# A change to a kernel

A Trainium2 kernel in raw Bass. Each change is traced through the code before it is run; then its result is given, and at the end why.

## The inputs

From the reference program:

~~~python
kernel_name = 'mk_gnn_preln_d1_gnn_r32_abf1c4'
~~~

The reference program's inputs, by name, type and shape:

~~~text
x: float32 [3125, 160]
src: int32 [53125]
dst: int32 [53125]
edge_attr_3: float32 [53125, 3]
edge_attr_64: float32 [53125, 64]
L0_gnn_W_skip0: float32 [64, 96]
L0_gnn_W_skip1: float32 [32, 32]
L0_gnn_W_nl0: float32 [64, 64]
L0_gnn_W_nl1: float32 [32, 32]
L0_gnn_W_fc1: float32 [64, 64]
L0_gnn_W_fc2: float32 [64, 224]
L0_gnn_W_out_s: float32 [96, 96]
L0_gnn_W_out_v: float32 [128, 32]
~~~

## The kernel

This version passes the check below. Parts that the changes do not touch are left out, as marked.

~~~python
from contextlib import ExitStack
import numpy as np
import concourse.bass as bass
from concourse import mybir
ALU = mybir.AluOpType
ACT = mybir.ActivationFunctionType
AXX = mybir.AxisListType.X
F32 = mybir.dt.float32
I32 = mybir.dt.int32
P = 128
N = 3125
E = 53125
S, V = 64, 32
F = S + 3 * V
FE = 64
NT = -(-N // P)
NPAD = NT * P
TILES = 416
HALF = TILES // 2
J = 4
GROUPS = TILES // J
BLOCKS = GROUPS // 2
UNROLL = 4
RING = 8
ROWS_RING = 16
GE = J * P
SO = S + V
M = SO + 3 * V
TABLE_ROWS = NPAD + P
DOT, SC, VE, CR, G_END = 0, V, V + S, V + S + 3 * V, V + S + 6 * V
E_W1, E_V, E_END = V + S, V + 2 * S, V + 2 * S + 6 * V
CHUNKS = ((0, E_W1), (E_W1, E_V + 2 * V), (E_V + 2 * V, E_END))
ROWS = tuple(b - a for a, b in CHUNKS)
Q = M
OUTS = M + V
CH = 5
EPS = 1e-5
W_FC1 = 0
W_FC2 = W_FC1 + P
W_MA = W_FC2 + 2 * S + 3 * V
W_MB = W_MA + SO
W_MC = W_MB + 3 * V
W_NS = W_MC + 3 * V
W_NV = W_NS + SO + S
W_ID = W_NV + 6 * V
W_LT = W_ID + P
W_DUMP = W_LT + P
W_END = W_DUMP + 1
NFC2 = 2 * S + 3 * V
STEPS = NT // CH
SCALES = ((0, 1), (1, 3), (3, 5))
LAST = [slice(a, min(a + n, NT)) for a, n in ((0, 5), (5, 5), (10, 5), (15, 5), (20, 3), (23, 2))]
TABLES = 3
BY_DVE = 3
ZR = 7
ZERO_RUNS = [(a, min(a + ZR, TABLE_ROWS // P)) for a in range(0, TABLE_ROWS // P, ZR)]
EARLY_GROUPS = 2
AHEAD = 7
SKEW = 3
LOOP = RING // 2
ROWS_LOOP = ROWS_RING // 2
WARM_UP = 2
PEEL = 2
TAIL = 4
PER_BLOCK = [len(range(t, 2 * J, TABLES)) for t in range(TABLES)]
DRAIN = BLOCKS - AHEAD
def table_of(b, p):
    turn = 2 * (b - DRAIN) if isinstance(b, int) and b > DRAIN else 0
    return (p + turn) % TABLES
def scattered(t, b, p):
    if isinstance(b, int) and b > DRAIN:
        return PER_BLOCK[t] * DRAIN + sum(table_of(k, q) == t for k in range(DRAIN, b + 1)
                                          for q in range(2 * J if k < b else p))
    return PER_BLOCK[t] * b + sum(q % TABLES == t for q in range(p))
def last_place(t):
    return max(p for p in range(2 * J) if table_of(BLOCKS - 1, p) == t)
ORDER = tuple(sorted(range(TABLES), key=last_place))
def tile_pairs(c):
    tt = LAST[c]
    return [slice(a, min(a + 2, tt.stop)) for a in range(tt.start, tt.stop, 2)]
PAIRED = [(c, p) for c in range(BY_DVE, len(LAST)) for p in tile_pairs(c)]
def valid(k, n):
    return not isinstance(k, int) or 0 <= k < n
def build_program(nc, x, wpack, edge_t, nodes_to, nodes_from, nodes_row, edge_vec, out):
    table = nc.dram_tensor("node_table", [NPAD, F], F32, kind="Internal").ap()
    sums = [nc.dram_tensor(f"sums_{j}", [TABLE_ROWS, M], F32, kind="Internal").ap() for j in range(TABLES)]
    with ExitStack() as ctx:
        def sb(name, shape, dt=F32):
            return ctx.enter_context(nc.sbuf_tensor(name, shape, dt))
        def ps(name, shape):
            return ctx.enter_context(nc.psum_tensor(name, shape, F32))
        def sem(name):
            return ctx.enter_context(nc.semaphore(name))
        w = sb("w", [P, W_END])
        ident = w[:, W_ID:W_ID + P]
        lower = w[:, W_LT:W_LT + P]
        x_sb = sb("x_sb", [P, NT, F])
        turn_space = sb("turn_space", [P, NT * F + NT * 2 * P])
        h_sb = turn_space[:, 0:NT * F].rearrange("p (t f) -> p t f", t=NT)
        spare = sb("spare", [P, max(NT * (S + M + 3 * V), UNROLL * J * (G_END + M))])
        node_out = spare[:, 0:NT * (S + M + 3 * V)].rearrange("p (t f) -> p t f", t=NT)
        bn = sb("bn", [P, NT, 6])
        mean_var = sb("mean_var", [P, NT, 2])
        node_std = sb("node_std", [P, 5, NT])
        eps = sb("eps", [P, 2])
        hT = turn_space[:, NT * F:].rearrange("p (t a n) -> p t a n", t=NT, a=2)
        zeros = sb("zeros", [P, ZR, M])
        rhat = sb("rhat", [P, TILES, 5])
        ef = sb("ef", [P, 2, GE])
# ... lines 110 to 113 left out
        rows_0 = sb("rows_0", [P, UNROLL, J, G_END])
# ... lines 115 to 125 left out
        before = sb("before", [P, 2, J, P])
# ... lines 127 to 132 left out
        vec = msg[:, :, :, :].rearrange("p k j f -> p (k j f)")[:, 0:3 * TILES].rearrange("p (t i) -> p t i", i=3)
        vlen = to_add_0[:, :, :, :].rearrange("p u j m -> p (u j m)")[:, 0:5 * TILES].rearrange("p (k t) -> p k t", k=5)
        hid_ps = ps("hid_ps", [P, GE])
        w_ps = [ps(f"w_ps{k}", [P, GE]) for k in range(2)]
        t_ps = [ps(f"t_ps{k}", [P, GE]) for k in range(2)]
        o_ps = [ps(f"o_ps{k}", [P, GE]) for k in range(2)]
        d_ps = ps("d_ps", [P, GE])
        w_in, vec_in = sem("w_in"), sem("vec_in")
        x_in = [sem(f"x_in{c}") for c in range(STEPS)]
        zero_set, zeroed, scaled = sem("zero_set"), sem("zeroed"), sem("scaled")
        eps_set, stats_ready, std_ready, rstd_ready, centered = (
            sem(n) for n in ("eps_set", "stats_ready", "std_ready", "rstd_ready", "centered"))
        small = sem("small")
        turned, turned_sb, projected, rows_ready, table_out, skip_out = (
            sem(n) for n in ("turned", "turned_sb", "projected", "rows_ready", "table_out", "skip_out"))
        sq_ready, len_ready, rhat_ready = (
            sem(n) for n in ("sq_ready", "len_ready", "rhat_ready"))
        features_in = [sem(f"features_in{k}") for k in range(2)]
        from_in = [sem(f"from_in{k}") for k in range(2)]
# ... lines 152 to 165 left out
        half_ready, total_ready, gate_ready, gated, out_ready, stored = (
            sem(n) for n in ("half_ready", "total_ready", "gate_ready", "gated", "out_ready", "stored"))
        x_d = x.rearrange("(p t) f -> p t f", t=NT)
        out_d = out.rearrange("(p t) f -> p t f", t=NT)
        table_d = table.rearrange("(p t) f -> p t f", t=NT)
        sums_d = [s[0:NPAD, :].rearrange("(p t) m -> p t m", t=NT) for s in sums]
        size = TABLES * CH * M
        part = [flat[:, k * size:(k + 1) * size].rearrange("p (j t m) -> p j t m", j=TABLES, t=CH)
                for flat, k in ((turn_space, 0), (turn_space, 1), (turn_space, 2), (spare, 0), (spare, 1), (spare, 2))]
        gates = to_add_0[:, :, :, :].rearrange("p u j m -> p (u j m)")[:, 0:NT * SO].rearrange("p (t s) -> p t s", s=SO)
        def landed(b, u, j):
            p = u % 2 * J + j
            t = table_of(b, p)
            return t, 16 * scattered(t, b, p + 1)
        def step_of(c):
            return slice(c * CH, (c + 1) * CH)
        block = ctx.enter_context(nc.Block())
        @block.sync
        def _(sp):
            for c in range(STEPS):
                sp.dma_start(x_sb[:, step_of(c), :], x_d[:, step_of(c), :]).then_inc(x_in[c], 16)
                if c == 0:
                    sp.dma_start(w[:], wpack).then_inc(w_in, 16)
                if c == 1:
                    sp.dma_start(vec, edge_vec).then_inc(vec_in, 16)
            sp.dma_start(to_idx[:], nodes_to).then_inc(to_in, 16)
            def load_features(b, par):
                if valid(b - 2, BLOCKS):
                    sp.wait_ge(fc1_done, b - 1)
                sp.dma_start(ef[:, par, :], edge_t[:, bass.ds(b * GE, GE)]).then_inc(features_in[par], 16)
            def load_from(b, par):
                if valid(b - 2, BLOCKS):
                    sp.wait_ge(idx_ready, 2 * b - 2)
                sp.dma_start(from_col[:, par, :], nodes_from[:, bass.ds(b * 2 * J, 2 * J)]).then_inc(from_in[par], 16)
                sp.dma_start(from_row[:, par, :],
                             nodes_row[:, bass.ds(b * 2 * GE, 2 * GE)].partition_broadcast(P)
                             ).then_inc(from_in[par], 16)
            for b in range(2):
                load_features(b, b)
            load_from(0, 0)
            sp.wait_ge(zero_set, 1)
            def clear(t, runs=ZERO_RUNS):
                for a, e in runs:
                    sp.dma_start(sums[t].rearrange("(p t) m -> p t m", p=P)[:, a:e, :],
                                 zeros[:, 0:e - a, :]).then_inc(zeroed, 16)
            clear(1)
            sp.dma_start(sums[0][NPAD:TABLE_ROWS, :], zeros[:, 0, :]).then_inc(zeroed, 16)
            for c in range(STEPS):
                sp.wait_ge(rows_ready, (c + 1) * CH)
                sp.dma_start(table_d[:, step_of(c), :], node_out[:, step_of(c), SO:SO + F]).then_inc(table_out, 16)
                clear(2, ZERO_RUNS[c:c + 1])
                sp.dma_start(sums_d[0][:, step_of(c), 0:SO], node_out[:, step_of(c), 0:SO]).then_inc(skip_out, 16)
                sp.dma_start(sums_d[0][:, step_of(c), SO:M], node_out[:, step_of(c), SO + F:]).then_inc(skip_out, 16)
            for b in range(LOOP):
                load_from(b + 1, (b + 1) % 2)
                load_features(b + 2, b % 2)
# ... lines 222 to 230 left out
            def load_sums(c, j, landed_in):
                n = LAST[c].stop - LAST[c].start
                sp.dma_start(part[c][:, j, 0:n], sums_d[j][:, LAST[c], :]).then_inc(landed_in[c], 16)
            first, second, last = ORDER
            for j in (first, second):
                sp.wait_ge(added[j], 16 * scattered(j, BLOCKS - 1, 2 * J))
                for c in range(BY_DVE):
                    load_sums(c, j, pairs_in)
            sp.wait_ge(added[last], 16 * scattered(last, BLOCKS - 1, 2 * J))
            for c in range(BY_DVE):
                load_sums(c, last, tables_in)
            for c in range(BY_DVE, len(LAST)):
                for j in ORDER:
                    load_sums(c, j, tables_in)
            for c, tt in enumerate(LAST):
                sp.wait_ge(out_ready, c + 1)
                sp.dma_start(out_d[:, tt, :], x_sb[:, tt, :]).then_inc(stored, 16)
            sp.wait_ge(stored, 16 * len(LAST))
        @block.gpsimd
        def _(pool):
            nc.gpsimd.memset(zeros[:], 0.0).then_inc(zero_set, 1)
            pool.wait_ge(vec_in, 16)
            for i in range(3):
                ins = nc.gpsimd.tensor_tensor(vlen[:, 2 + i, :], vec[:, :, i], vec[:, :, i], ALU.mult)
            ins.then_inc(sq_ready, 1)
            pool.wait_ge(sq_ready, 1)
            nc.gpsimd.tensor_tensor(vlen[:, 2, :], vlen[:, 2, :], vlen[:, 3, :], ALU.add).then_inc(sq_ready, 1)
            pool.wait_ge(sq_ready, 2)
            nc.gpsimd.tensor_tensor(vlen[:, 0, :], vlen[:, 2, :], vlen[:, 4, :], ALU.add).then_inc(sq_ready, 1)
            def gathers(b, v):
                for h in range(2):
                    if valid(b - ROWS_LOOP, BLOCKS):
                        pool.wait_ge(prod_ready, 4 * (b - ROWS_LOOP) + 2 * h + 2)
                    elif b == 0 and h == 0:
                        pool.wait_ge(table_out, 16 * STEPS)
                    elif b == UNROLL // 2 and h == 0:
                        pool.wait_ge(skip_out, 16 * 2 * STEPS)
                    for j in range(J):
                        pool.indirect_dma_start(
                            rows[2 * v + h][:, j, SC:CR], None, table,
                            bass.IndirectOffsetOnAxis(ap=to_idx[:, (2 * b + h) * J + j:(2 * b + h) * J + j + 1], axis=0),
                        ).then_inc(gathered[2 * v + h], 16)
            def scatters(b, v):
                for h in range(2):
                    pool.wait_ge(idx_ready, 2 * b + h + 1)
                    for j in range(J):
                        p = h * J + j
                        t = table_of(b, p)
                        if j % 2 == 0:
                            pool.wait_ge(sums_ready, 4 * b + 2 * h + 1 + j // 2)
                        if scattered(t, b, p) == 0:
                            pool.wait_ge(zeroed, 16 * (2 * len(ZERO_RUNS) + 1))
                        else:
                            pool.wait_ge(added[t], 16 * scattered(t, b, p))
                        pool.indirect_dma_start(
                            sums[t], bass.IndirectOffsetOnAxis(ap=add_idx[:, 2 * v + h, j:j + 1], axis=0),
                            to_add[2 * v + h][:, j, :], None, compute_op=ALU.add,
                        ).then_inc(added[t], 16)
            pool.wait_ge(to_in, 16)
            for b in range(AHEAD):
                gathers(b, b % ROWS_LOOP)
            for b in range(BLOCKS):
                if b + AHEAD < BLOCKS:
                    gathers(b + AHEAD, (b + AHEAD) % ROWS_LOOP)
                scatters(b, b % LOOP)
        @block.tensor
        def _(pe):
            pe.wait_ge(w_in, 16)
            for _ in range(WARM_UP):
                nc.tensor.matmul(d_ps[:], ident, w[:, 0:GE], start=True, stop=True)
            def turn_node(t):
                if t % CH == 0:
                    pe.wait_ge(centered, t // CH + 1)
                if t >= 2:
                    pe.wait_ge(turned_sb, t - 1)
                nc.tensor.transpose(t_ps[t % 2][0:3 * V, 0:P], h_sb[:, t, 0:3 * V], ident)
                nc.tensor.transpose(t_ps[t % 2][0:3 * V, P:2 * P], h_sb[:, t, S:F], ident).then_inc(turned, 1)
            def project_node(t):
                op = (o_ps + w_ps)[t % 4]
                pe.wait_ge(turned_sb, t + 1)
                if t >= 4:
                    pe.wait_ge(rows_ready, t - 3)
                nc.tensor.matmul(op[:, 0:SO + S], hT[0:S, t, 0, :], w[0:S, W_NS:W_NS + SO + S],
                                 start=True, stop=False, skip_group_check=True)
                nc.tensor.matmul(op[:, SO + S:SO + S + 6 * V], hT[0:3 * V, t, 1, :], w[0:3 * V, W_NV:W_NV + 6 * V],
                                 start=False, stop=True, skip_group_check=True).then_inc(projected, 1)
            turn_node(0)
            for t in range(NT):
                if t + 1 < NT:
                    turn_node(t + 1)
                project_node(t)
            def fc1(b, par, i):
                if not valid(b, BLOCKS):
                    return
                pe.wait_ge(features_in[par], 16 * (i + 1))
                if valid(b - 1, BLOCKS):
                    pe.wait_ge(hid_ready, b)
                nc.tensor.matmul(hid_ps[:], w[:, W_FC1:W_FC1 + P], ef[:, par, :],
                                 start=True, stop=True).then_inc(fc1_done, 1)
            def fc2(g, u, b):
                if not valid(g, GROUPS):
                    return
                par, h = u // 2, u % 2
                if h == 0:
                    pe.wait_ge(hid_ready, b + 1)
                if isinstance(g, int) and g == 0:
                    pe.wait_ge(rows_ready, NT)
                if valid(g - 1, GROUPS):
                    pe.wait_ge(prod_ready, 2 * g)
                for q in range(2):
                    cols = slice((2 * h + q) * P, (2 * h + q + 1) * P)
                    for m in range(2):
# ... lines 343 to 346 left out
                        if q == 1:
                            ins.then_inc(fc2_done, 1)
            def turn(g, u, c):
                if not valid(g, GROUPS):
                    return
                if c == 0:
                    pe.wait_ge(prod_ready, 2 * g + 2)
                if valid(g - 1, GROUPS) or c == 2:
                    pe.wait_ge(pT_ready, 3 * g + c - 1)
# ... lines 356 to 409 left out
            for k, (c, tt) in enumerate(PAIRED):
                n, a = tt.stop - tt.start, tt.start - LAST[c].start
                if a == 0:
                    pe.wait_ge(tables_in[c], 16 * TABLES)
                for j in range(TABLES):
                    ins = nc.tensor.matmul((w_ps + t_ps + o_ps)[k][:, 0:n * M], ident,
                                           part[c][:, j, a:a + n, :].rearrange("p t m -> p (t m)"),
                                           start=(j == 0), stop=(j == TABLES - 1), skip_group_check=True)
                ins.then_inc(pair_summed, 1)
        @block.scalar
        def _(act):
            act.wait_ge(eps_set, 1)
            nc.scalar.activation(eps[:, 1:2], eps[:, 0:1], ACT.Sqrt)
            def deviation(n):
                first, end = SCALES[n]
                tt = slice(first * CH, end * CH)
                act.wait_ge(stats_ready, end)
                nc.scalar.activation(node_std[:, 0, tt], mean_var[:, tt, 1], ACT.Sqrt,
                                     bias=eps[:, 0:1]).then_inc(std_ready, 1)
            def copy_node(t):
                act.wait_ge(turned, t + 1)
                nc.scalar.activation(hT[0:3 * V, t, :, :],
                                     t_ps[t % 2][0:3 * V, 0:2 * P].rearrange("p (a b) -> p a b", a=2),
                                     ACT.Copy).then_inc(turned_sb, 1)
            def copy_products(t):
                act.wait_ge(projected, t + 1)
                nc.scalar.activation(node_out[:, t, :], (o_ps + w_ps)[t % 4][:, 0:SO + S + 6 * V], ACT.Copy,
                                     scale=node_std[:, 1, t:t + 1]).then_inc(rows_ready, 1)
            deviation(0)
            for t in range(NT + 1):
                if t < NT:
                    copy_node(t)
                if t == NT // 2:
                    act.wait_ge(sq_ready, 3)
                    nc.scalar.activation(vlen[:, 1, :], vlen[:, 0, :], ACT.Sqrt).then_inc(len_ready, 1)
                for n, (first, end) in enumerate(SCALES):
                    if n > 0 and t == first * CH - 1:
                        deviation(n)
                    if t == first * CH + 1:
                        act.wait_ge(rstd_ready, n + 1)
                if t >= 1:
                    copy_products(t - 1)
            def hidden(b, par):
                if not valid(b, BLOCKS):
                    return
                act.wait_ge(fc1_done, b + 1)
                if valid(b - 2, BLOCKS):
                    act.wait_ge(fc2_done, 4 * b - 4)
                nc.scalar.activation(hid[:, par, :], hid_ps[:], ACT.Relu).then_inc(hid_ready, 1)
            def copy_turned(g, u, c):
                if not valid(g, GROUPS):
                    return
                act.wait_ge(prod_turned, 3 * g + c + 1)
                if valid(g - 2, GROUPS):
                    act.wait_ge(out_done, 2 * g - 2)
                nc.scalar.activation(pT[c][u % 2][:], t_ps[(3 * u + c) % 2][0:ROWS[c], :],
                                     ACT.Copy).then_inc(pT_ready, 1)
# ... lines 467 to 507 left out
            def gate(c, tt):
                nc.scalar.activation(gates[:, tt, :], part[c][:, 0, 0:tt.stop - tt.start, 0:SO],
                                     ACT.Sigmoid).then_inc(gate_ready, 1)
# ... lines 511 to 513 left out
            for k, (c, tt) in enumerate(PAIRED):
                n, a = tt.stop - tt.start, tt.start - LAST[c].start
                act.wait_ge(pair_summed, k + 1)
                nc.scalar.activation(part[c][:, 0, a:a + n, :].rearrange("p t m -> p (t m)"),
                                     (w_ps + t_ps + o_ps)[k][:, 0:n * M], ACT.Copy).then_inc(pair_copied, 1)
                if tt.stop == LAST[c].stop:
                    act.wait_ge(pair_copied, k + 1)
                    gate(c, LAST[c])
        @block.vector
        def _(dve):
            nc.vector.memset(eps[:, 0:1], EPS).then_inc(eps_set, 1)
            def statistics(c):
                dve.wait_ge(x_in[c], 16)
                for t in range(c * CH, (c + 1) * CH):
                    ins = nc.vector.bn_stats(bn[:, t, :], x_sb[:, t, :])
                ins.then_inc(small, 1)
                dve.wait_ge(small, small_at(1))
                for t in range(c * CH, (c + 1) * CH):
                    ins = nc.vector.bn_aggr(mean_var[:, t, :], bn[:, t, :])
                ins.then_inc(stats_ready, 1)
            count = [0]
            def small_at(n):
                count[0] += n
                return count[0]
            def refined(root, square, inv, t0, add):
                nc.vector.reciprocal(inv, root).then_inc(small, 1)
                dve.wait_ge(small, small_at(1))
                nc.vector.scalar_tensor_tensor(t0, square, add, inv, ALU.add, ALU.mult).then_inc(small, 1)
                dve.wait_ge(small, small_at(1))
                nc.vector.tensor_tensor(t0, t0, inv, ALU.mult).then_inc(small, 1)
                dve.wait_ge(small, small_at(1))
                nc.vector.tensor_scalar(t0, t0, -0.5, 1.5, ALU.mult, ALU.add).then_inc(small, 1)
                dve.wait_ge(small, small_at(1))
                return nc.vector.tensor_tensor(inv, inv, t0, ALU.mult)
            def center(c):
                dve.wait_ge(stats_ready, c + 1)
                for t in range(c * CH, (c + 1) * CH):
                    ins = nc.vector.tensor_scalar(h_sb[:, t, :], x_sb[:, t, :], mean_var[:, t, 0:1], 0.0,
                                                  ALU.subtract, ALU.max)
                ins.then_inc(centered, 1)
            def inverse(n):
                dve.wait_ge(std_ready, n + 1)
                tt = slice(SCALES[n][0] * CH, SCALES[n][1] * CH)
                refined(node_std[:, 0, tt], mean_var[:, tt, 1], node_std[:, 1, tt], node_std[:, 3, tt],
                        EPS).then_inc(rstd_ready, 1)
            for c in range(STEPS):
                statistics(c)
                center(c)
                for n, (first, end) in enumerate(SCALES):
                    if c + 1 == end:
                        inverse(n)
            dve.wait_ge(len_ready, 1)
            refined(vlen[:, 1, :], vlen[:, 0, :], vlen[:, 3, :], vlen[:, 2, :], 0.0).then_inc(small, 1)
            dve.wait_ge(small, small_at(1))
            for a, n in ((0, 3), (3, 2)):
                ins = nc.vector.tensor_tensor(rhat[:, :, a:a + n], vec[:, :, 0:n],
                                              vlen[:, 3, :].unsqueeze(2).broadcast_to([P, TILES, n]), ALU.mult)
            ins.then_inc(rhat_ready, 1)
            dve.wait_ge(w_in, 16)
            for r0 in range(0, P, V):
                for wc, n, scale in ((W_MA, SO, 1.0), (W_MB, 3 * V, 3 ** 0.5 if r0 < S else 1.0),
                                     (W_MC, 3 * V, 1.0 if r0 < V else 1.5 ** 0.5)):
                    if wc == W_MA and r0 >= SO:
                        continue
                    ins = nc.vector.tensor_scalar(w[r0:r0 + V, wc:wc + n], w[r0:r0 + V, wc:wc + n],
                                                  scale / 32.0, None, ALU.mult)
            ins.then_inc(scaled, 1)
            dve.wait_ge(scaled, 1)
            dve.wait_ge(rhat_ready, 1)
            def vecs(ap, n):
                return ap.rearrange("p j (i k) -> p j i k", i=n)
            def unit(g, a, n):
                return rhat[:, bass.ds(g * J, J), a:a + n].unsqueeze(3).broadcast_to([P, J, n, V])
            def cross_products(g, u, i):
                if not valid(g, GROUPS):
                    return
                dve.wait_ge(gathered[u], 16 * J * (i + 1))
                if valid(g - 1, GROUPS):
                    dve.wait_ge(crossed, g)
                for dst, i0, n, v0, r0 in ((0, 0, 2, 1, 2), (0, 2, 1, 0, 1), (1, 0, 1, 2, 1), (1, 1, 2, 0, 2),
                                           (2, 0, 3, 0, 0)):
                    ins = nc.vector.tensor_tensor(
                        vecs(crs[:, dst, :, i0 * V:(i0 + n) * V], n),
                        vecs(rows[u][:, :, VE + v0 * V:VE + (v0 + n) * V], n),
                        unit(g, r0, n), ALU.mult)
                ins.then_inc(products, 1)
            def cross_sums(g, u):
                if not valid(g, GROUPS):
                    return
                dve.wait_ge(products, g + 1)
                nc.vector.tensor_tensor(rows[u][:, :, CR:G_END], crs[:, 0], crs[:, 1], ALU.subtract)
                nc.vector.tensor_reduce(rows[u][:, :, DOT:SC], crs[:, 2].rearrange("p j (i k) -> p j k i", i=3),
                                        AXX, ALU.add).then_inc(crossed, 1)
# ... lines 607 to 642 left out
            def same_nodes(g, u, i):
                if not valid(g, GROUPS):
                    return
                par, h, k = u // 2 % 2, u % 2, u % 2
                dve.wait_ge(from_in[par], 32 * (2 * i + u // 4 + 1))
                if valid(g - 2, GROUPS):
                    dve.wait_ge(summed, 2 * g - 2)
                    dve.wait_ge(idx_ready, g - 1)
                for j in range(J):
                    row = from_row[:, par, (h * J + j) * P:(h * J + j + 1) * P]
                    col = from_col[:, par, h * J + j:h * J + j + 1]
                    nc.vector.tensor_scalar(same[:, k, j, :], row, col, None, ALU.is_equal)
                    nc.vector.scalar_tensor_tensor(before[:, k, j, :], row, col, lower, ALU.is_equal, ALU.mult,
                                                   accum_out=key[:, 0, k, j:j + 1])
                nc.vector.tensor_scalar(key[:, 1, k, :], from_col[:, par, h * J:(h + 1) * J], -1.0,
                                        w[:, W_DUMP:W_DUMP + 1], ALU.mult, ALU.add).then_inc(same_ready, 1)
            def repeats(g, u):
                if not valid(g, GROUPS):
                    return
                k = u % 2
                dve.wait_ge(same_ready, g + 1)
                nc.vector.scalar_tensor_tensor(key[:, 2, k, :], key[:, 0, k, :], 0.5, key[:, 1, k, :],
                                               ALU.is_gt, ALU.mult).then_inc(repeats_ready, 1)
            def rows_to_add(g, u, b):
                if not valid(g, GROUPS):
                    return
                par, h, k = u // 2 % 2, u % 2, u % 2
                dve.wait_ge(repeats_ready, g + 1)
                if valid(g - RING, GROUPS):
                    for j in range(J - TABLES, J):
                        t, n = landed(b - LOOP, u, j)
                        dve.wait_ge(added[t], n)
                nc.vector.tensor_tensor(add_idx[:, u, :], key[:, 2, k, :], from_col[:, par, h * J:(h + 1) * J],
                                        ALU.add).then_inc(idx_ready, 1)
# ... lines 677 to 696 left out
                same_nodes(g, g, 0)
                repeats(g, g)
                rows_to_add(g, g, g // 2)
            cross_products(0, 0, 0)
            cross_sums(0, 0)
            for u in range(ROWS_RING + SKEW):
                step(0, u)
# ... lines 704 to 706 left out
            for u in range(SKEW, GROUPS % ROWS_RING + TAIL - 2):
                step(GROUPS // ROWS_RING, u)
            def pair_total(c, tt):
                a, b, _ = ORDER
                pc = part[c][:, :, 0:tt.stop - tt.start]
                dve.wait_ge(pairs_in[c], 16 * 2)
                nc.vector.tensor_tensor(pc[:, a], pc[:, a], pc[:, b], ALU.add).then_inc(half_ready, 1)
            def total(c, tt):
                a, _, last = ORDER
                pc = part[c][:, :, 0:tt.stop - tt.start]
                dve.wait_ge(half_ready, c + 1)
                dve.wait_ge(tables_in[c], 16)
                nc.vector.tensor_tensor(pc[:, 0], pc[:, a], pc[:, last], ALU.add).then_inc(total_ready, 1)
            def finish(c, tt):
                n = tt.stop - tt.start
                pc, gt, xt = part[c][:, 0, 0:n], gates[:, tt, :], x_sb[:, tt, :]
                dve.wait_ge(gate_ready, c + 1)
                nc.vector.tensor_tensor(pc[:, :, 0:S], pc[:, :, 0:S], gt[:, :, 0:S], ALU.mult)
                vm = pc[:, :, SO:M].rearrange("p t (i k) -> p t i k", i=3)
                nc.vector.tensor_tensor(vm, vm, gt[:, :, S:SO].unsqueeze(2).broadcast_to([P, n, 3, V]),
                                        ALU.mult).then_inc(gated, 1)
                dve.wait_ge(gated, c + 1)
                nc.vector.tensor_tensor(xt[:, :, 0:S], xt[:, :, 0:S], pc[:, :, 0:S], ALU.add)
                xv = xt[:, :, S:F].rearrange("p t (k i) -> p t i k", i=3)
                nc.vector.tensor_tensor(xv[:, :, 0:2], xv[:, :, 0:2], vm[:, :, 1:3], ALU.add)
                nc.vector.tensor_tensor(xv[:, :, 2], xv[:, :, 2], vm[:, :, 0], ALU.add).then_inc(out_ready, 1)
            for c in range(BY_DVE):
                pair_total(c, LAST[c])
            for c, tt in enumerate(LAST):
# ... lines 736 to 740 left out
def pack_weights(skip0, skip1, nl0, nl1, fc1, fc2, out_s, out_v):
    w = np.zeros((P, W_END), np.float32)
    def put(r, c, a):
        w[r:r + a.shape[0], c:c + a.shape[1]] = a
    for h in range(2):
        put(FE * h, W_FC1 + FE * h, fc1)
        c = W_FC2
        w0, w1, w2, w3, w4 = fc2[:, 0:64], fc2[:, 64:128], fc2[:, 128:160], fc2[:, 160:192], fc2[:, 192:224]
        for a in (w3, w0, w1, w2, w4):
            put(FE * h, c, a)
            c += a.shape[1]
    put(0, W_MA, out_s[S:])
    put(V, W_MA, out_s[:S])
    put(0, W_MB + 2 * V, out_v[0:S])
    put(S, W_MB, out_v[S:S + V])
    put(S + V, W_MB + V, out_v[S:S + V])
    put(0, W_MC, out_v[S:S + V])
    for i in range(3):
        put(V + i * V, W_MC + (i + 1) % 3 * V, out_v[S + V:])
        w[i:3 * V:3, W_NV + i * V:W_NV + (i + 1) * V] = nl1
        w[i:3 * V:3, W_NV + (3 + (i + 1) % 3) * V:W_NV + (4 + (i + 1) % 3) * V] = skip1
    put(0, W_NS, skip0)
    put(0, W_NS + SO, nl0)
    put(0, W_ID, np.eye(P, dtype=np.float32))
    put(0, W_LT, np.tril(np.ones((P, P), np.float32), -1))
    w[:, W_DUMP] = NPAD + np.arange(P)
    return w
def kernel(x, src, dst, edge_attr_3, edge_attr_64, L0_gnn_W_skip0, L0_gnn_W_skip1, L0_gnn_W_nl0, L0_gnn_W_nl1,
           L0_gnn_W_fc1, L0_gnn_W_fc2, L0_gnn_W_out_s, L0_gnn_W_out_v):
    import concourse.bacc as bacc
    from concourse.bass_utils import run_bass_kernel_spmd
    def padded(a, n, fill=0):
        a = np.asarray(a)
        rest = np.full((n - a.shape[0],) + a.shape[1:], fill, a.dtype)
        return np.concatenate([a, rest])
    def in_blocks(a):
        tiles = padded(a, TILES * P, 1 if a.ndim == 2 else 0).reshape(2, BLOCKS, 2, J // 2, P, -1)
        return np.ascontiguousarray(tiles.transpose(1, 2, 0, 3, 4, 5)).reshape(TILES, P, -1)
    src, dst = np.asarray(src), np.asarray(dst)
    ea = np.asarray(edge_attr_3)
    ef = padded(edge_attr_64, TILES * P).reshape(2, HALF * P, FE).transpose(0, 2, 1).reshape(2 * FE, HALF * P)
    arrays = {
        "x": padded(x, NPAD),
        "wpack": pack_weights(*(np.asarray(a) for a in (
            L0_gnn_W_skip0, L0_gnn_W_skip1, L0_gnn_W_nl0, L0_gnn_W_nl1, L0_gnn_W_fc1, L0_gnn_W_fc2,
            L0_gnn_W_out_s, L0_gnn_W_out_v))),
# ... lines 787 to 793 left out
    aps = {n: nc.dram_tensor(n, a.shape, mybir.dt.from_np(a.dtype), kind="ExternalInput").ap()
           for n, a in arrays.items()}
    out = nc.dram_tensor("out", (NPAD, F), F32, kind="ExternalOutput").ap()
# ... lines 797 to 800 left out
~~~

## The check

Each version is built for the chip and then run in the instruction-level simulator with its race detector on. The run must end, and the outputs must be finite and agree with the reference within bounds. A version can fail by a data race, a semaphore race, a deadlock, NaN or inf, wrong values, a read of memory that it has not written, or a refusal by the build. The simulator fills memory that was never written with NaN and refuses most reads of bytes that still belong to an earlier tile.

## Change 1, to the kernel above

~~~diff
--- before.py
+++ after.py
@@ -35,20 +35,25 @@
 OUTS = M + V
 CH = 5
 EPS = 1e-5
-W_FC1 = 0
+W_ID = 0
+W_NA = W_ID + P
+W_NC = W_NA + SO + 6 * V + S - 2 * V
+W_NC_LAST = W_NC + 4 * 2 * V
+W_FC1 = W_NC_LAST + 2 * V
 W_FC2 = W_FC1 + P
 W_MA = W_FC2 + 2 * S + 3 * V
 W_MB = W_MA + SO
 W_MC = W_MB + 3 * V
-W_NS = W_MC + 3 * V
-W_NV = W_NS + SO + S
-W_ID = W_NV + 6 * V
-W_LT = W_ID + P
+W_LT = W_MC + 3 * V
 W_DUMP = W_LT + P
 W_END = W_DUMP + 1
+NA = W_NC - W_NA
+NODE_SKIP, NODE_ROWS = 2 * V, 2 * V + SO
 NFC2 = 2 * S + 3 * V
-STEPS = NT // CH
-SCALES = ((0, 1), (1, 3), (3, 5))
+QUADS = [slice(a, min(a + 4, NT)) for a in range(0, NT, 4)]
+STEPS = len(QUADS) - 1
+NODE_STEPS = QUADS[:-2] + [slice(QUADS[-2].start, NT)]
+SCALES = ((0, 1), (1, 2), (2, 4), (4, 6))
 LAST = [slice(a, min(a + n, NT)) for a, n in ((0, 5), (5, 5), (10, 5), (15, 5), (20, 3), (23, 2))]
 TABLES = 3
 BY_DVE = 3
@@ -96,14 +101,16 @@
         lower = w[:, W_LT:W_LT + P]
         x_sb = sb("x_sb", [P, NT, F])
         turn_space = sb("turn_space", [P, NT * F + NT * 2 * P])
-        h_sb = turn_space[:, 0:NT * F].rearrange("p (t f) -> p t f", t=NT)
+        h_quads = [turn_space[:, tt.start * F:tt.stop * F].rearrange("p (f t) -> p f t", t=tt.stop - tt.start)
+                   for tt in QUADS]
         spare = sb("spare", [P, max(NT * (S + M + 3 * V), UNROLL * J * (G_END + M))])
         node_out = spare[:, 0:NT * (S + M + 3 * V)].rearrange("p (t f) -> p t f", t=NT)
         bn = sb("bn", [P, NT, 6])
         mean_var = sb("mean_var", [P, NT, 2])
         node_std = sb("node_std", [P, 5, NT])
         eps = sb("eps", [P, 2])
-        hT = turn_space[:, NT * F:].rearrange("p (t a n) -> p t a n", t=NT, a=2)
+        hT = turn_space[:, NT * F:NT * (F + P)].rearrange("p (t n) -> p t n", t=NT)
+        hT_3 = turn_space[:, NT * (F + P):NT * (F + P) + len(QUADS) * P].rearrange("p (q n) -> p q n", n=P)
         zeros = sb("zeros", [P, ZR, M])
         rhat = sb("rhat", [P, TILES, 5])
         ef = sb("ef", [P, 2, GE])
@@ -137,7 +144,7 @@
         t_ps = [ps(f"t_ps{k}", [P, GE]) for k in range(2)]
         o_ps = [ps(f"o_ps{k}", [P, GE]) for k in range(2)]
         d_ps = ps("d_ps", [P, GE])
-        w_in, vec_in = sem("w_in"), sem("vec_in")
+        w_in, w_rest_in, vec_in = sem("w_in"), sem("w_rest_in"), sem("vec_in")
         x_in = [sem(f"x_in{c}") for c in range(STEPS)]
         zero_set, zeroed, scaled = sem("zero_set"), sem("zeroed"), sem("scaled")
         eps_set, stats_ready, std_ready, rstd_ready, centered = (
@@ -145,6 +152,7 @@
         small = sem("small")
         turned, turned_sb, projected, rows_ready, table_out, skip_out = (
             sem(n) for n in ("turned", "turned_sb", "projected", "rows_ready", "table_out", "skip_out"))
+        thirds_done, thirds_ready = sem("thirds_done"), sem("thirds_ready")
         sq_ready, len_ready, rhat_ready = (
             sem(n) for n in ("sq_ready", "len_ready", "rhat_ready"))
         features_in = [sem(f"features_in{k}") for k in range(2)]
@@ -177,17 +185,17 @@
             p = u % 2 * J + j
             t = table_of(b, p)
             return t, 16 * scattered(t, b, p + 1)
-        def step_of(c):
-            return slice(c * CH, (c + 1) * CH)
+        out_sb = rows_0[:, :, :, :].rearrange("p u j f -> p (u j f)")[:, 0:NT * F].rearrange("p (t f) -> p t f", t=NT)
         block = ctx.enter_context(nc.Block())
         @block.sync
         def _(sp):
             for c in range(STEPS):
-                sp.dma_start(x_sb[:, step_of(c), :], x_d[:, step_of(c), :]).then_inc(x_in[c], 16)
+                sp.dma_start(x_sb[:, NODE_STEPS[c], :], x_d[:, NODE_STEPS[c], :]).then_inc(x_in[c], 16)
                 if c == 0:
-                    sp.dma_start(w[:], wpack).then_inc(w_in, 16)
-                if c == 1:
+                    sp.dma_start(w[:, 0:W_FC1], wpack[:, 0:W_FC1]).then_inc(w_in, 16)
+                if c == 2:
                     sp.dma_start(vec, edge_vec).then_inc(vec_in, 16)
+            sp.dma_start(w[:, W_FC1:W_END], wpack[:, W_FC1:W_END]).then_inc(w_rest_in, 16)
             sp.dma_start(to_idx[:], nodes_to).then_inc(to_in, 16)
             def load_features(b, par):
                 if valid(b - 2, BLOCKS):
@@ -210,12 +218,13 @@
                                  zeros[:, 0:e - a, :]).then_inc(zeroed, 16)
             clear(1)
             sp.dma_start(sums[0][NPAD:TABLE_ROWS, :], zeros[:, 0, :]).then_inc(zeroed, 16)
-            for c in range(STEPS):
-                sp.wait_ge(rows_ready, (c + 1) * CH)
-                sp.dma_start(table_d[:, step_of(c), :], node_out[:, step_of(c), SO:SO + F]).then_inc(table_out, 16)
+            for c, tt in enumerate(NODE_STEPS):
+                sp.wait_ge(rows_ready, tt.stop)
+                sp.wait_ge(thirds_ready, c + 1 if c + 1 < STEPS else len(QUADS))
+                sp.dma_start(table_d[:, tt, :], node_out[:, tt, NODE_ROWS:NODE_ROWS + F]).then_inc(table_out, 16)
                 clear(2, ZERO_RUNS[c:c + 1])
-                sp.dma_start(sums_d[0][:, step_of(c), 0:SO], node_out[:, step_of(c), 0:SO]).then_inc(skip_out, 16)
-                sp.dma_start(sums_d[0][:, step_of(c), SO:M], node_out[:, step_of(c), SO + F:]).then_inc(skip_out, 16)
+            for to, at, n in ((0, NODE_SKIP, SO), (SO + V, 0, 2 * V), (SO, NODE_ROWS + F, V)):
+                sp.dma_start(sums_d[0][:, :, to:to + n], node_out[:, :, at:at + n]).then_inc(skip_out, 16)
             for b in range(LOOP):
                 load_from(b + 1, (b + 1) % 2)
                 load_features(b + 2, b % 2)
@@ -244,12 +253,13 @@
                     load_sums(c, j, tables_in)
             for c, tt in enumerate(LAST):
                 sp.wait_ge(out_ready, c + 1)
-                sp.dma_start(out_d[:, tt, :], x_sb[:, tt, :]).then_inc(stored, 16)
+                sp.dma_start(out_d[:, tt, :], out_sb[:, tt, :]).then_inc(stored, 16)
             sp.wait_ge(stored, 16 * len(LAST))
         @block.gpsimd
         def _(pool):
             nc.gpsimd.memset(zeros[:], 0.0).then_inc(zero_set, 1)
             pool.wait_ge(vec_in, 16)
+            pool.wait_ge(centered, STEPS)
             for i in range(3):
                 ins = nc.gpsimd.tensor_tensor(vlen[:, 2 + i, :], vec[:, :, i], vec[:, :, i], ALU.mult)
             ins.then_inc(sq_ready, 1)
@@ -264,7 +274,7 @@
                     elif b == 0 and h == 0:
                         pool.wait_ge(table_out, 16 * STEPS)
                     elif b == UNROLL // 2 and h == 0:
-                        pool.wait_ge(skip_out, 16 * 2 * STEPS)
+                        pool.wait_ge(skip_out, 16 * 3)
                     for j in range(J):
                         pool.indirect_dma_start(
                             rows[2 * v + h][:, j, SC:CR], None, table,
@@ -295,30 +305,42 @@
                 scatters(b, b % LOOP)
         @block.tensor
         def _(pe):
+            pe.wait_ge(x_in[0], 16)
+            for _ in range(WARM_UP):
+                nc.tensor.matmul(d_ps[:], x_sb[:, 0, 0:P],
+                                 x_sb[:, 0:4, :].rearrange("p t f -> p (t f)")[:, 0:GE], start=True, stop=True)
             pe.wait_ge(w_in, 16)
-            for _ in range(WARM_UP):
-                nc.tensor.matmul(d_ps[:], ident, w[:, 0:GE], start=True, stop=True)
-            def turn_node(t):
-                if t % CH == 0:
-                    pe.wait_ge(centered, t // CH + 1)
-                if t >= 2:
-                    pe.wait_ge(turned_sb, t - 1)
-                nc.tensor.transpose(t_ps[t % 2][0:3 * V, 0:P], h_sb[:, t, 0:3 * V], ident)
-                nc.tensor.transpose(t_ps[t % 2][0:3 * V, P:2 * P], h_sb[:, t, S:F], ident).then_inc(turned, 1)
+            def turn_quad(q):
+                tt = QUADS[q]
+                n = tt.stop - tt.start
+                pe.wait_ge(centered, min(q, STEPS - 1) + 1)
+                if q >= 1:
+                    pe.wait_ge(turned_sb, q)
+                for k in range(n):
+                    nc.tensor.transpose(t_ps[0][:, k * P:(k + 1) * P], h_quads[q][:, 0:P, k], ident)
+                nc.tensor.transpose(hid_ps[0:n * V, 0:P],
+                                    h_quads[q][:, P:F, :].rearrange("p f t -> p (f t)"), ident).then_inc(turned, 1)
             def project_node(t):
-                op = (o_ps + w_ps)[t % 4]
-                pe.wait_ge(turned_sb, t + 1)
+                pe.wait_ge(turned_sb, t // 4 + 1)
                 if t >= 4:
                     pe.wait_ge(rows_ready, t - 3)
-                nc.tensor.matmul(op[:, 0:SO + S], hT[0:S, t, 0, :], w[0:S, W_NS:W_NS + SO + S],
-                                 start=True, stop=False, skip_group_check=True)
-                nc.tensor.matmul(op[:, SO + S:SO + S + 6 * V], hT[0:3 * V, t, 1, :], w[0:3 * V, W_NV:W_NV + 6 * V],
-                                 start=False, stop=True, skip_group_check=True).then_inc(projected, 1)
-            turn_node(0)
-            for t in range(NT):
-                if t + 1 < NT:
-                    turn_node(t + 1)
-                project_node(t)
+                nc.tensor.matmul((o_ps + w_ps)[t % 4][:, 0:NA], hT[:, t, :], w[:, W_NA:W_NA + NA],
+                                 start=True, stop=True).then_inc(projected, 1)
+            def project_thirds(q):
+                n = QUADS[q].stop - QUADS[q].start
+                wc = W_NC if n == 4 else W_NC_LAST
+                if q >= 2:
+                    pe.wait_ge(thirds_ready, q - 1)
+                nc.tensor.matmul((d_ps, t_ps[1])[q % 2][:, 0:n * 2 * V], hT_3[0:n * V, q, :], w[0:n * V, wc:wc + n * 2 * V],
+                                 start=True, stop=True).then_inc(thirds_done, 1)
+            turn_quad(0)
+            for q, tt in enumerate(QUADS):
+                for t in range(tt.start, tt.stop):
+                    if t % 4 == 2:
+                        turn_quad(q + 1)
+                    project_node(t)
+                project_thirds(q)
+            pe.wait_ge(w_rest_in, 16)
             def fc1(b, par, i):
                 if not valid(b, BLOCKS):
                     return
@@ -335,6 +357,7 @@
                     pe.wait_ge(hid_ready, b + 1)
                 if isinstance(g, int) and g == 0:
                     pe.wait_ge(rows_ready, NT)
+                    pe.wait_ge(thirds_ready, len(QUADS))
                 if valid(g - 1, GROUPS):
                     pe.wait_ge(prod_ready, 2 * g)
                 for q in range(2):
@@ -422,33 +445,35 @@
             nc.scalar.activation(eps[:, 1:2], eps[:, 0:1], ACT.Sqrt)
             def deviation(n):
                 first, end = SCALES[n]
-                tt = slice(first * CH, end * CH)
+                tt = slice(NODE_STEPS[first].start, NODE_STEPS[end - 1].stop)
                 act.wait_ge(stats_ready, end)
                 nc.scalar.activation(node_std[:, 0, tt], mean_var[:, tt, 1], ACT.Sqrt,
                                      bias=eps[:, 0:1]).then_inc(std_ready, 1)
-            def copy_node(t):
-                act.wait_ge(turned, t + 1)
-                nc.scalar.activation(hT[0:3 * V, t, :, :],
-                                     t_ps[t % 2][0:3 * V, 0:2 * P].rearrange("p (a b) -> p a b", a=2),
+            def copy_quad(q):
+                tt = QUADS[q]
+                n = tt.stop - tt.start
+                act.wait_ge(turned, q + 1)
+                nc.scalar.activation(hT[:, tt, :], t_ps[0][:, 0:n * P].rearrange("p (t n) -> p t n", n=P), ACT.Copy)
+                nc.scalar.activation(hT_3[0:n * V, q, :], hid_ps[0:n * V, 0:P],
                                      ACT.Copy).then_inc(turned_sb, 1)
             def copy_products(t):
                 act.wait_ge(projected, t + 1)
-                nc.scalar.activation(node_out[:, t, :], (o_ps + w_ps)[t % 4][:, 0:SO + S + 6 * V], ACT.Copy,
+                nc.scalar.activation(node_out[:, t, 0:NA], (o_ps + w_ps)[t % 4][:, 0:NA], ACT.Copy,
                                      scale=node_std[:, 1, t:t + 1]).then_inc(rows_ready, 1)
             deviation(0)
-            for t in range(NT + 1):
-                if t < NT:
-                    copy_node(t)
-                if t == NT // 2:
-                    act.wait_ge(sq_ready, 3)
-                    nc.scalar.activation(vlen[:, 1, :], vlen[:, 0, :], ACT.Sqrt).then_inc(len_ready, 1)
+            copy_quad(0)
+            for q, tt in enumerate(QUADS):
                 for n, (first, end) in enumerate(SCALES):
-                    if n > 0 and t == first * CH - 1:
-                        deviation(n)
-                    if t == first * CH + 1:
+                    if q == first and q < STEPS:
+                        if n > 0:
+                            deviation(n)
                         act.wait_ge(rstd_ready, n + 1)
-                if t >= 1:
-                    copy_products(t - 1)
+                for t in range(tt.start, tt.stop):
+                    if t % 4 == 2 and q + 1 < len(QUADS):
+                        copy_quad(q + 1)
+                    copy_products(t)
+            act.wait_ge(sq_ready, 3)
+            nc.scalar.activation(vlen[:, 1, :], vlen[:, 0, :], ACT.Sqrt).then_inc(len_ready, 1)
             def hidden(b, par):
                 if not valid(b, BLOCKS):
                     return
@@ -524,11 +549,11 @@
             nc.vector.memset(eps[:, 0:1], EPS).then_inc(eps_set, 1)
             def statistics(c):
                 dve.wait_ge(x_in[c], 16)
-                for t in range(c * CH, (c + 1) * CH):
+                for t in range(NODE_STEPS[c].start, NODE_STEPS[c].stop):
                     ins = nc.vector.bn_stats(bn[:, t, :], x_sb[:, t, :])
                 ins.then_inc(small, 1)
                 dve.wait_ge(small, small_at(1))
-                for t in range(c * CH, (c + 1) * CH):
+                for t in range(NODE_STEPS[c].start, NODE_STEPS[c].stop):
                     ins = nc.vector.bn_aggr(mean_var[:, t, :], bn[:, t, :])
                 ins.then_inc(stats_ready, 1)
             count = [0]
@@ -547,29 +572,36 @@
                 return nc.vector.tensor_tensor(inv, inv, t0, ALU.mult)
             def center(c):
                 dve.wait_ge(stats_ready, c + 1)
-                for t in range(c * CH, (c + 1) * CH):
-                    ins = nc.vector.tensor_scalar(h_sb[:, t, :], x_sb[:, t, :], mean_var[:, t, 0:1], 0.0,
+                for t in range(NODE_STEPS[c].start, NODE_STEPS[c].stop):
+                    ins = nc.vector.tensor_scalar(h_quads[t // 4][:, :, t % 4], x_sb[:, t, :], mean_var[:, t, 0:1], 0.0,
                                                   ALU.subtract, ALU.max)
                 ins.then_inc(centered, 1)
             def inverse(n):
                 dve.wait_ge(std_ready, n + 1)
-                tt = slice(SCALES[n][0] * CH, SCALES[n][1] * CH)
+                tt = slice(NODE_STEPS[SCALES[n][0]].start, NODE_STEPS[SCALES[n][1] - 1].stop)
                 refined(node_std[:, 0, tt], mean_var[:, tt, 1], node_std[:, 1, tt], node_std[:, 3, tt],
                         EPS).then_inc(rstd_ready, 1)
+            def thirds(q):
+                tt = QUADS[q]
+                n = tt.stop - tt.start
+                for k, (first, end) in enumerate(SCALES):
+                    if first <= min(q, STEPS - 1) < end:
+                        dve.wait_ge(rstd_ready, k + 1)
+                dve.wait_ge(thirds_done, q + 1)
+                nc.vector.tensor_tensor(
+                    node_out[:, tt, NA:], (d_ps, t_ps[1])[q % 2][:, 0:n * 2 * V].rearrange("p (t f) -> p t f", t=n),
+                    node_std[:, 1, tt].unsqueeze(2).broadcast_to([P, n, 2 * V]), ALU.mult).then_inc(thirds_ready, 1)
             for c in range(STEPS):
                 statistics(c)
                 center(c)
                 for n, (first, end) in enumerate(SCALES):
                     if c + 1 == end:
                         inverse(n)
-            dve.wait_ge(len_ready, 1)
-            refined(vlen[:, 1, :], vlen[:, 0, :], vlen[:, 3, :], vlen[:, 2, :], 0.0).then_inc(small, 1)
-            dve.wait_ge(small, small_at(1))
-            for a, n in ((0, 3), (3, 2)):
-                ins = nc.vector.tensor_tensor(rhat[:, :, a:a + n], vec[:, :, 0:n],
-                                              vlen[:, 3, :].unsqueeze(2).broadcast_to([P, TILES, n]), ALU.mult)
-            ins.then_inc(rhat_ready, 1)
-            dve.wait_ge(w_in, 16)
+                if c >= 3:
+                    thirds(c - 3)
+            for q in range(STEPS - 3, len(QUADS)):
+                thirds(q)
+            dve.wait_ge(w_rest_in, 16)
             for r0 in range(0, P, V):
                 for wc, n, scale in ((W_MA, SO, 1.0), (W_MB, 3 * V, 3 ** 0.5 if r0 < S else 1.0),
                                      (W_MC, 3 * V, 1.0 if r0 < V else 1.5 ** 0.5)):
@@ -579,7 +611,15 @@
                                                   scale / 32.0, None, ALU.mult)
             ins.then_inc(scaled, 1)
             dve.wait_ge(scaled, 1)
-            dve.wait_ge(rhat_ready, 1)
+            def vector_lengths():
+                dve.wait_ge(len_ready, 1)
+                refined(vlen[:, 1, :], vlen[:, 0, :], vlen[:, 3, :], vlen[:, 2, :], 0.0).then_inc(small, 1)
+                dve.wait_ge(small, small_at(1))
+                for a, n in ((0, 3), (3, 2)):
+                    ins = nc.vector.tensor_tensor(rhat[:, :, a:a + n], vec[:, :, 0:n],
+                                                  vlen[:, 3, :].unsqueeze(2).broadcast_to([P, TILES, n]), ALU.mult)
+                ins.then_inc(rhat_ready, 1)
+                dve.wait_ge(rhat_ready, 1)
             def vecs(ap, n):
                 return ap.rearrange("p j (i k) -> p j i k", i=n)
             def unit(g, a, n):
@@ -697,6 +737,7 @@
                 same_nodes(g, g, 0)
                 repeats(g, g)
                 rows_to_add(g, g, g // 2)
+            vector_lengths()
             cross_products(0, 0, 0)
             cross_sums(0, 0)
             for u in range(ROWS_RING + SKEW):
@@ -719,17 +760,18 @@
                 nc.vector.tensor_tensor(pc[:, 0], pc[:, a], pc[:, last], ALU.add).then_inc(total_ready, 1)
             def finish(c, tt):
                 n = tt.stop - tt.start
-                pc, gt, xt = part[c][:, 0, 0:n], gates[:, tt, :], x_sb[:, tt, :]
+                pc, gt, xt, ot = part[c][:, 0, 0:n], gates[:, tt, :], x_sb[:, tt, :], out_sb[:, tt, :]
                 dve.wait_ge(gate_ready, c + 1)
                 nc.vector.tensor_tensor(pc[:, :, 0:S], pc[:, :, 0:S], gt[:, :, 0:S], ALU.mult)
                 vm = pc[:, :, SO:M].rearrange("p t (i k) -> p t i k", i=3)
                 nc.vector.tensor_tensor(vm, vm, gt[:, :, S:SO].unsqueeze(2).broadcast_to([P, n, 3, V]),
                                         ALU.mult).then_inc(gated, 1)
                 dve.wait_ge(gated, c + 1)
-                nc.vector.tensor_tensor(xt[:, :, 0:S], xt[:, :, 0:S], pc[:, :, 0:S], ALU.add)
-                xv = xt[:, :, S:F].rearrange("p t (k i) -> p t i k", i=3)
-                nc.vector.tensor_tensor(xv[:, :, 0:2], xv[:, :, 0:2], vm[:, :, 1:3], ALU.add)
-                nc.vector.tensor_tensor(xv[:, :, 2], xv[:, :, 2], vm[:, :, 0], ALU.add).then_inc(out_ready, 1)
+                nc.vector.tensor_tensor(ot[:, :, 0:S], xt[:, :, 0:S], pc[:, :, 0:S], ALU.add)
+                xv = xt[:, :, S:F].rearrange("p t (i k) -> p t i k", i=3)
+                ov = ot[:, :, S:F].rearrange("p t (k i) -> p t i k", i=3)
+                nc.vector.tensor_tensor(ov[:, :, 0:2], xv[:, :, 0:2], vm[:, :, 1:3], ALU.add)
+                nc.vector.tensor_tensor(ov[:, :, 2], xv[:, :, 2], vm[:, :, 0], ALU.add).then_inc(out_ready, 1)
             for c in range(BY_DVE):
                 pair_total(c, LAST[c])
             for c, tt in enumerate(LAST):
@@ -757,10 +799,16 @@
     put(0, W_MC, out_v[S:S + V])
     for i in range(3):
         put(V + i * V, W_MC + (i + 1) % 3 * V, out_v[S + V:])
-        w[i:3 * V:3, W_NV + i * V:W_NV + (i + 1) * V] = nl1
-        w[i:3 * V:3, W_NV + (3 + (i + 1) % 3) * V:W_NV + (4 + (i + 1) % 3) * V] = skip1
-    put(0, W_NS, skip0)
-    put(0, W_NS + SO, nl0)
+    put(0, W_NA + NODE_SKIP, skip0)
+    put(0, W_NA + NODE_ROWS, nl0)
+    for i in range(2):
+        put(S + i * V, W_NA + i * V, skip1)
+        put(S + i * V, W_NA + NODE_ROWS + S + i * V, nl1)
+    for t in range(4):
+        w[t::4, W_NC + t * 2 * V:W_NC + t * 2 * V + V] = nl1
+        w[t::4, W_NC + t * 2 * V + V:W_NC + (t + 1) * 2 * V] = skip1
+    w[0:V, W_NC_LAST:W_NC_LAST + V] = nl1
+    w[0:V, W_NC_LAST + V:W_NC_LAST + 2 * V] = skip1
     put(0, W_ID, np.eye(P, dtype=np.float32))
     put(0, W_LT, np.tril(np.ones((P, P), np.float32), -1))
     w[:, W_DUMP] = NPAD + np.arange(P)
@@ -779,8 +827,9 @@
     src, dst = np.asarray(src), np.asarray(dst)
     ea = np.asarray(edge_attr_3)
     ef = padded(edge_attr_64, TILES * P).reshape(2, HALF * P, FE).transpose(0, 2, 1).reshape(2 * FE, HALF * P)
+    by_component = np.concatenate([np.arange(S), S + np.arange(3 * V).reshape(V, 3).T.reshape(-1)])
     arrays = {
-        "x": padded(x, NPAD),
+        "x": np.ascontiguousarray(padded(x, NPAD)[:, by_component]),
         "wpack": pack_weights(*(np.asarray(a) for a in (
             L0_gnn_W_skip0, L0_gnn_W_skip1, L0_gnn_W_nl0, L0_gnn_W_nl1, L0_gnn_W_fc1, L0_gnn_W_fc2,
             L0_gnn_W_out_s, L0_gnn_W_out_v))),
~~~

### Trace

1. Hunks in order.
- Constants: new weight layout `W_NA`, `W_NC`, `NA`; `QUADS`, `STEPS`, `NODE_STEPS`, four `SCALES`.
- `h_quads`, `hT`, `hT_3`: new views of `turn_space`.
- New semaphores `w_rest_in`, `thirds_done`, `thirds_ready`.
- `out_sb`: view of `rows_0`.
- SP: split weight load, table store waits, three skip stores, output from `out_sb`.
- Pool: wait on `centered`; `skip_out` count 48.
- PE: warm-up on `x_sb`; `turn_quad` (`t_ps[0]`, `hid_ps`), `project_node`, `project_thirds` (`d_ps`, `t_ps[1]`); `fc2` wait.
- ACT: `copy_quad`, `deviation` placement, `vlen` root moved.
- DVE: `center` into `h_quads`, `thirds`, `vector_lengths` moved, `finish` writes `out_sb`.
- Host: weight packing, `x` columns by component.

2. Numbers. NT = 25, F = 160, M = 192. `W_NA` = 128, NA = 96+192+64−64 = 288, `W_NC` = 416, `W_FC1` = 736. `QUADS` has 7 entries, 0:4 … 20:24, 24:25. STEPS = 6; `NODE_STEPS` = 0:4, 4:8, 8:12, 12:16, 16:20, 20:25. A `node_out` row is 352 = 288 + 64. `hT_3` ends at 25·288 + 896 = 8096 of 10400. `out_sb` needs 4000 of 4·4·288 = 4608. `w` grows by about 350 floats. `ZERO_RUNS` has 4 runs; `ZERO_RUNS[c:c + 1]` is empty for c = 4, 5, so `zeroed` still totals 16·9.

3. PE loop bounds. `if t % 4 == 2: turn_quad(q + 1)` fires at t = 2, 6, …, 22, giving q+1 = 1 … 6; quad 6 holds only t = 24, so `QUADS[7]` is never indexed. `turned` reaches 7, as does `copy_quad`. `copy_quad(q)` is issued before any `copy_products` of its quad.

4. Does ACT/DVE/PE deadlock? ACT order: dev0, cq0, rstd≥1, cp0, cp1, cq1, cp2, cp3, dev1, rstd≥2, cp4, cp5, cq2, cp6, cp7, dev2 (stats≥4), rstd≥3, … cq4, cp14, cp15, dev3 (stats≥6), rstd≥4. DVE order: s0 c0 inv0, s1 c1 inv1, s2 c2, s3 c3 inv2 th0, s4 c4 th1, s5 c5 inv3 th2, th3 … th6.
- inv1 needs dev1, after cq1, which needs `centered` ≥ 2, given before inv1.
- inv2 needs dev2, after cq2 (`centered` ≥ 3, given). PE reaches `turn_quad(2)` past `project_thirds(0)`, which has no wait.
- inv3 needs dev3, after cp15 and cq4. PE passes `project_thirds(2)`, waiting `thirds_ready` ≥ 1 (th0, before inv3); `turn_quad(4)` at t = 14 needs `centered` ≥ 5, given; `project_node(15)` precedes `project_thirds(3)`, which needs ≥ 2 (th1). No cycle.
- th2 … th6 follow inv3; `project_thirds(q)` needs th(q−2) only. The chain ends.
- `len_ready` needs `sq_ready` ≥ 3, which needs `centered` ≥ 6; `vector_lengths` comes later on DVE.

5. PSUM reuse in the node stage. `t_ps[0]` and `hid_ps[:, 0:P]` are rewritten by `turn_quad(q)` after `turned_sb` ≥ q, incremented on the second copy; ScalarE's queue is strict FIFO per the Trainium skill, PSUM page, and the increment covers both reads. `project_node` rings four banks with `rows_ready` ≥ t−3. `project_thirds(q)` reuses its bank after `thirds_ready` ≥ q−1, that is th(q−2). Its read of `hT_3[.., q]` follows `pe.wait_ge(turned_sb, t // 4 + 1)`. Widths: 288 and 256 columns, inside a bank. The warm-up writes to `d_ps` precede `project_thirds(0)` on PE, whose matmuls complete in program order.

6. Handover to the edge stage. The first `fc1` overwrites `hid_ps`; PE has passed `turned_sb` ≥ 7 at `project_node(24)`, so cq6's read is done. `fc2(0)` waits `rows_ready` ≥ 25 and `thirds_ready` ≥ 7 before `w_ps`; `turn` and later users of `t_ps` and `d_ps` are left out in placement, but `turn` waits `prod_ready`. PE's reads of `W_FC1` onward follow `pe.wait_ge(w_rest_in, 16)`; DVE's reads of `lower` and `W_DUMP` follow `dve.wait_ge(w_rest_in, 16)`.

7. `node_std[:, 1]`. `thirds(q)` waits `rstd_ready` ≥ k+1: q=0→1, 1→2, 2,3→3, 4,5,6→4; each inverse precedes on DVE. SCALES slices: 0:4, 4:8, 8:16, 16:25, matching the ACT waits at q = 0, 1, 2, 4. `deviation` waits `stats_ready` ≥ end, covering its tiles. `small_at` is counted in trace order, which stays DVE program order.

8. `node_out` writers. ACT writes `0:NA`, DVE writes `NA:` of the same rows: disjoint bytes. The table store reads 160:320, spanning both; it waits `rows_ready` ≥ tt.stop and `thirds_ready` ≥ c+1, or 7 at c = 5. The skip stores come after those last waits. `skip_out` gets three increments of 16 and the only printed wait is the full 48. Scatters into `sums[0]` start after `gathers(2)`, which holds that wait, since AHEAD = 7. `table_out` wait is 96 = all six. Destination ranges 0:96, 128:192, 96:128 cover M once.

9. Values, node side. `put(S + i*V, W_NA + i*V, skip1)`: columns 0:32 skip of component 0, 32:64 component 1; 64:160 skip0; 160:224 nl0; 224:288 nl1 of components 0, 1. `hT` holds features 0:128 = scalars, component 0, component 1 after `by_component` (reshape (V,3).T gives i·V+k order from original k·3+i). Thirds: `"p f t -> p (f t)"` gives row f·4+t, and `w[t::4, …] = nl1` puts nl1[f] at row 4f+t, 32 rows. Output block t is nl1 then skip1, so 288:320 is nl of component 2, and 320:352 its skip. For n = 1 the rows are f, matching `W_NC_LAST`. Table: scalars, components 0, 1, 2, as before. The old layout put skip component i at slot (i+1)%3; the new stores send component 2 to SO (slot 0), components 0, 1 to SO+V (slots 1, 2). They agree. `bn_stats` over all F is unaffected by the column order.

10. Strides. `h_quads[q]` is [P, 160, n]; `[:, 0:P, k]` has step n, 4 in a full quad, and `[:, P:F, :]` merges contiguously into 32·n. Transpose outputs are fp32, contiguous, [128,128] and [n·32,128]. A strided free dim on dim 1 stays inside the partition row, which the SBUF page's rule on partition steps permits. `center` writes `h_quads[6][:, :, 0]` for t = 24. `thirds` has one PSUM tensor input.

11. `finish`. `xv` is now (i k), `ov` is (k i): output component 0, 1 gets slots 1, 2, component 2 gets slot 0; original order is restored. The three writes to `ot` are disjoint elements and cover F. Is `rows_0` free? Its gathers were awaited by `cross_products` through `gathered`; its DVE accesses (`cross_sums`, the left-out products) precede `finish`, and `finish` waits `gate_ready`, downstream of `tables_in`, `added`, and so of the last products. Any readers of `rows` on other engines would be in left-out lines; any feeding the sums sits on that same chain. The store waits `out_ready`.

12. Moved `vector_lengths`. `vlen` aliases `to_add_0`, `vec` aliases `msg`. It runs after the early `rows_to_add` but before `cross_products(0, 0, 0)`; writers of `msg` and `to_add` depend on products that need `rhat`, and `dve.wait_ge(rhat_ready, 1)` closes the reads. Scatters wait `sums_ready`. The head of the early loop is left out. The PE warm-up reads `x_sb[:, 0:4]` after `x_in[0]`, which covers tiles 0:4.

13. Weighing. No count disagrees, no wait cycle appears, and the value layout maps onto the old one. The riskiest new access is the write of `out_sb` over `rows_0`, closed by `dve.wait_ge(gate_ready, c + 1)` through the chain from the final scatters; next come the stride-4 transpose inputs and the `t_ps[1]`/`d_ps` handover, closed by `pe.wait_ge(thirds_ready, len(QUADS))`. The version is expected to pass.

Verdict before the run: it passes the check (chance of passing: 72 in 100).

### Result

The version passed the check. It also gave the right result on a Trainium2 chip.

## Why change 1 passed

A near version failed with a data race:

~~~text
PsumBankConflict: PSUM bank conflict (core 0): DVE READ(d_ps) and the earlier PE WRITE(d_ps) both use PSUM bank 7, partitions 0-31, and nothing orders them: the earlier instruction is PE instruction #27 and engine DVE is only synchronized with PE instructions through #26.
Prior Instruction I-3639 :  PE Matmult out=[dt.float32@d_ps_set+256:[[512, 128], [1, 256]]] in=[dt.float32@w_set+416:[[1505, 128], [1, 256]], dt.float32@turn_space_set+7328:[[10400, 128], [1, 128]]] start_tensor_calc=True stop_tensor_calc=True tile_size=(128, 128) tile_position=(0, 0)  update:S[thirds_done]++1
[cut]
~~~

From that version to this one (the hunks that bear on the fault; 2 others are left out):

~~~diff
--- before.py
+++ after.py
@@ -332,7 +332,6 @@
                 if q >= 2:
                     pe.wait_ge(thirds_ready, q - 1)
-                at = q % 2 * 4 * 2 * V
-                nc.tensor.matmul(d_ps[:, at:at + n * 2 * V], hT_3[0:n * V, q, :], w[0:n * V, wc:wc + n * 2 * V],
-                                 start=True, stop=True, skip_group_check=True).then_inc(thirds_done, 1)
+                nc.tensor.matmul((d_ps, t_ps[1])[q % 2][:, 0:n * 2 * V], hT_3[0:n * V, q, :], w[0:n * V, wc:wc + n * 2 * V],
+                                 start=True, stop=True).then_inc(thirds_done, 1)
             turn_quad(0)
             for q, tt in enumerate(QUADS):
@@ -590,7 +589,6 @@
                         dve.wait_ge(rstd_ready, k + 1)
                 dve.wait_ge(thirds_done, q + 1)
-                at = q % 2 * 4 * 2 * V
                 nc.vector.tensor_tensor(
-                    node_out[:, tt, NA:], d_ps[:, at:at + n * 2 * V].rearrange("p (t f) -> p t f", t=n),
+                    node_out[:, tt, NA:], (d_ps, t_ps[1])[q % 2][:, 0:n * 2 * V].rearrange("p (t f) -> p t f", t=n),
                     node_std[:, 1, tt].unsqueeze(2).broadcast_to([P, n, 2 * V]), ALU.mult).then_inc(thirds_ready, 1)
             for c in range(STEPS):
~~~

The tightest place is the PSUM handoff between `project_thirds` on PE and `thirds` on DVE. `pe.wait_ge(thirds_ready, q - 1)` starts at q = 2 and covers only `thirds(q - 2)`, so the matmul for quad q can overlap the DVE read of quad q − 1. The expression `(d_ps, t_ps[1])[q % 2]`, on both sides, puts those two in different banks, and the node-stage transposes leave `t_ps[1]` alone.

The rule comes from the Trainium skill, "PSUM — Partial Sum Buffer": two engines on one bank and quadrant collide even on disjoint columns. The message agrees.

The near version used two halves of `d_ps`, with `at = q % 2 * 4 * 2 * V`. I-3639 writes `d_ps_set+256` from `turn_space_set+7328` = 25·288 + 128, so it is `project_thirds(1)`, which has no `thirds_ready` wait. Counted from the warm-up it is the 27th PE instruction, and #26 is `project_node(7)`. The DVE read is likely `thirds(0)` on columns 0:256. It waits for `thirds_done` ≥ 1 and, through `std_ready` ≥ 3, knows PE only up to `project_node(7)`.

The passing version keeps the same two waits; the separate bank is what protects it. The near version was not run on a chip.

The trace in hindsight. Step 5 decided it: `project_thirds(q)` returns to a bank only after `thirds(q - 2)`. It did not spell out that neighbouring quads must sit in separate banks, and step 13 ranked `out_sb` above this risk.

Step 2 is false in "`w` grows by about 350 floats": `W_END` goes from 1249 to 1505, so 256.

Steps 6, 11 and 12 rested partly on left-out lines: later users of `t_ps` and `d_ps`, readers of `rows`, and writers of `msg` and `to_add`. The race detector found nothing there. The build accepted the stride-4 transpose inputs, and the chip run gave the right result with them.

To carry over. When a change double-buffers a matmul output that VectorE or ScalarE reads, with a wait that reaches back two trips, check that the two slots are separate PSUM banks and not column halves of one bank.
